# Correlation PSUM banks: the matmul fills, the Activation evacuation and the semaphore counts between them, regrouped from per tile to per bank

A Trainium2 kernel in raw Bass, reviewed for correctness before it was run.

## The reference

~~~python
import numpy as np
import jax
import jax.numpy as jnp
def _softmax(x, axis=-1):
    return jax.nn.softmax(x, axis=axis)
def _gelu(x):
    return jax.nn.gelu(x, approximate=True)
def _silu(x):
    return jax.nn.silu(x)
def _sigmoid(x):
    return jax.nn.sigmoid(x)
def _layernorm(x, axis=-1, eps=1e-05):
    m = jnp.mean(x, axis=axis, keepdims=True)
    v = jnp.var(x, axis=axis, keepdims=True)
    return (x - m) / jnp.sqrt(v + eps)
def _scatter_add(tgt, idx, src, axis=0):
    return tgt.at[idx].add(src)
def _segment_sum(src, seg, n):
    return jax.ops.segment_sum(src, seg, n)
kernel_name = 'mk_flamingo_gated_d1_seqx_r4_828ff6'
def setup_inputs(seed: int=0):
    np.random.seed(seed)
    _w = jnp.asarray
    def _rec_inputs():
        import jax
        import jax.numpy as jnp
        _rk = jax.random.key(seed)
        x = -0.000125 + 0.9999 * jax.random.normal(jax.random.fold_in(_rk, 1), (8, 256, 1024), jnp.float32)
        _lenS = 256 - jax.random.randint(jax.random.fold_in(_rk, 7), (8,), 0, max(1, 256 // 4) + 1, jnp.int32)
        _lenS2 = 256 - jax.random.randint(jax.random.fold_in(_rk, 8), (8,), 0, max(1, 256 // 4) + 1, jnp.int32)
        _ctx_4096P = jax.random.normal(jax.random.fold_in(_rk, 11), (8, 16, 1024), jnp.float32)
        _ctx_4096c = jax.random.dirichlet(jax.random.fold_in(_rk, 511), 0.3 * jnp.ones((16,), jnp.float32), (8, 256))
        _ctx_4096t = jnp.einsum('bsk,bkd->bsd', _ctx_4096c, _ctx_4096P)
        _ctx_4096t = _ctx_4096t * jax.lax.rsqrt(jnp.mean(jnp.square(_ctx_4096t)) + 1e-12) * 0.953939
        ctx_4096 = -1.52775e-05 + 0.999936 * (_ctx_4096t + 0.3 * jax.random.normal(jax.random.fold_in(_rk, 611), (8, 256, 1024), jnp.float32))
        _g = jax.random.normal(jax.random.fold_in(_rk, 9001), (2, 1), jnp.float32)
        _g = jnp.sign(_g) * jnp.maximum(jnp.abs(_g), 1.0) + (_g == 0) * 1.0
        g_xattn = _g[0]
        g_ffn = _g[1]
        return (x, ctx_4096, g_xattn, g_ffn)
    x, ctx_4096, g_xattn, g_ffn = _rec_inputs()
    def _L0_xattn_setup():
        import jax, jax.numpy as jnp
        import numpy as np
        H = 8
        C = 2
        def _autocorrelation(Q, K, V):
            B, L, D = Q.shape
            d = D // H
            q = Q.reshape(B, L, H, d).transpose(0, 2, 1, 3)
            k = K.reshape(B, L, H, d).transpose(0, 2, 1, 3)
            v = V.reshape(B, L, H, d).transpose(0, 2, 1, 3)
            qf = jnp.fft.fft(q, axis=2)
            kf = jnp.fft.fft(k, axis=2)
            corr = jnp.fft.ifft(qf * jnp.conj(kf), axis=2).real
            topk = int(C * np.log(L))
            w, idx = jax.lax.top_k(corr.transpose(0, 1, 3, 2), topk)
            w = jax.nn.softmax(w, axis=-1)
            pos = jnp.arange(L)[:, None]
            out = jnp.zeros_like(v)
            for i in range(topk):
                g = jnp.minimum(idx[:, :, None, :, i] + pos, L - 1)
                out = out + w[:, :, None, :, i] * jnp.take_along_axis(v, g, axis=2)
            return out.transpose(0, 2, 1, 3).reshape(B, L, D)
        key = jax.random.key(seed)
        k1, k2, k3 = jax.random.split(key, 3)
        B, L, D = (16, 128, 1024)
        Q = jax.random.normal(k1, (B, L, D), dtype=jnp.float32)
        K = jax.random.normal(k2, (B, L, D), dtype=jnp.float32)
        V = jax.random.normal(k3, (B, L, D), dtype=jnp.float32)
        return {'Q': Q, 'K': K, 'V': V}
    _L0_xattn_all = _L0_xattn_setup()
    _L0_xattn_in = {k: v for k, v in _L0_xattn_all.items() if k in ()}
    del _L0_xattn_all
    def _L0_ffn_setup():
        import jax, jax.numpy as jnp
        import numpy as np
        B_SZ, S, D_IN, D_OUT = (4, 1024, 1024, 1024)
        E, R = (16, 16)
        key = jax.random.key(seed)
        ks = jax.random.split(key, 6)
        x = jax.random.normal(ks[0], (B_SZ, S, D_IN), dtype=jnp.float32)
        W = jax.random.normal(ks[1], (D_OUT, D_IN), dtype=jnp.float32) * (1.0 / np.sqrt(D_IN))
        b = jax.random.normal(ks[2], (D_OUT,), dtype=jnp.float32) * 0.01
        A = jax.random.normal(ks[3], (E, R, D_IN), dtype=jnp.float32) * (1.0 / np.sqrt(D_IN))
        Bw = jax.random.normal(ks[4], (E, D_OUT, R), dtype=jnp.float32) * (1.0 / np.sqrt(R))
        probs = jax.random.uniform(ks[5], (E,), dtype=jnp.float32)
        probs = probs / jnp.sum(probs)
        return {'x': x, 'W': W, 'b': b, 'A': A, 'B': Bw, 'probs': probs}
    _L0_ffn_all = _L0_ffn_setup()
    _L0_ffn_in = {k: v for k, v in _L0_ffn_all.items() if k in ('W', 'b', 'A', 'B', 'probs')}
    del _L0_ffn_all
    return {'x': x, 'ctx_4096': ctx_4096, 'g_xattn': g_xattn, 'g_ffn': g_ffn, 'L0_ffn_W': _L0_ffn_in['W'], 'L0_ffn_b': _L0_ffn_in['b'], 'L0_ffn_A': _L0_ffn_in['A'], 'L0_ffn_B': _L0_ffn_in['B'], 'L0_ffn_probs': _L0_ffn_in['probs']}
def reference(x, ctx_4096, g_xattn, g_ffn, L0_ffn_W, L0_ffn_b, L0_ffn_A, L0_ffn_B, L0_ffn_probs):
    import jax
    import jax.numpy as jnp
    def _L0_xattn_ref(Q, K, V):
        import jax, jax.numpy as jnp
        import numpy as np
        H = 8
        C = 2
        def _autocorrelation(Q, K, V):
            B, L, D = Q.shape
            d = D // H
            q = Q.reshape(B, L, H, d).transpose(0, 2, 1, 3)
            k = K.reshape(B, L, H, d).transpose(0, 2, 1, 3)
            v = V.reshape(B, L, H, d).transpose(0, 2, 1, 3)
            qf = jnp.fft.fft(q, axis=2)
            kf = jnp.fft.fft(k, axis=2)
            corr = jnp.fft.ifft(qf * jnp.conj(kf), axis=2).real
            topk = int(C * np.log(L))
            w, idx = jax.lax.top_k(corr.transpose(0, 1, 3, 2), topk)
            w = jax.nn.softmax(w, axis=-1)
            pos = jnp.arange(L)[:, None]
            out = jnp.zeros_like(v)
            for i in range(topk):
                g = jnp.minimum(idx[:, :, None, :, i] + pos, L - 1)
                out = out + w[:, :, None, :, i] * jnp.take_along_axis(v, g, axis=2)
            return out.transpose(0, 2, 1, 3).reshape(B, L, D)
        return _autocorrelation(Q, K, V)
    def _L0_ffn_ref(x, W, b, A, B, probs):
        import jax, jax.numpy as jnp
        import numpy as np
        B_SZ, S, D_IN, D_OUT = (4, 1024, 1024, 1024)
        E, R = (16, 16)
        out = jnp.einsum('bsd,od->bso', x, W) + b
        h = jnp.einsum('bsd,erd->bser', x, A)
        contrib = jnp.einsum('bser,e,eor->bso', h, probs, B)
        return out + contrib
    x = x + jnp.tanh(g_xattn[0]) * _L0_xattn_ref(_layernorm(x, axis=-1), ctx_4096, ctx_4096)
    x = x + jnp.tanh(g_ffn[0]) * _L0_ffn_ref(_layernorm(x, axis=-1), L0_ffn_W, L0_ffn_b, L0_ffn_A, L0_ffn_B, L0_ffn_probs)
    return x
_drawn_inputs = setup_inputs
def setup_inputs(seed=0):
    import zlib
    import numpy as np
    out = dict(_drawn_inputs(seed))
    spreads = {}
    factors = {'L0_ffn_b': 8.0}
    for name, (base, spread) in spreads.items():
        noise = np.random.default_rng([zlib.crc32(name.encode()), seed]).standard_normal(out[name].shape)
        drawn = base * np.exp(spread * noise) if base else spread * noise
        out[name] = jnp.asarray(drawn.astype(out[name].dtype))
    for name, factor in factors.items():
        out[name] = (out[name] * factor).astype(out[name].dtype)
    return out
~~~

## The kernel before

This version failed with a data race:

~~~text
PsumBankConflict: PSUM bank conflict (core 0): Activation READ(bank4) and the earlier PE WRITE(bank4) both use PSUM bank 4, partitions 0-31, and nothing orders them: the earlier instruction is PE instruction #10 and engine Activation is only synchronized with PE instructions through #8. Two engines may not access one 2048-byte PSUM bank within the same 32-partition quadrant at the same time, reads included and whether or not their bytes overlap (here partitions 0-127 on PE and 0-127 on Activation): the bank is one single-ported RAM per partition and the hardware does not arbitrate. On trn2 the NEFF runs to completion and NRT reports TRAINIUM_NC_ERROR_TYPE_PSUM_COLLISION (NRT_EXEC_COMPLETED_WITH_ERR, code 1004), a colliding read can return corrupted data and a colliding Activation or DVE write is mostly dropped; measured for every pairing of a PE write, an Activation read or write and a DVE read or write in one block, clean across quadrants and across banks. Order the two with a semaphore wait, or put them on different banks. (neuron-cc's scheduler fences such pairs, in a pass concourse does not run; Tile serializes the accesses to each PSUM bank.)
Prior Instruction I-235 :  PE Matmult out=[dt.float32@bank4_set+256:[[512, 128], [1, 256]]] in=[dt.float32@tab_set+768:[[2178, 128], [1, 256]], dt.float32@corr_im_set+128:[[512, 128], [1, 128]]] start_tensor_calc=False stop_tensor_calc=True tile_size=(128, 128) tile_position=(0, 0)  update:S[c_full]++1
[cut]
~~~

~~~python
from contextlib import ExitStack
import concourse.bass as bass
from concourse import mybir
F32 = mybir.dt.float32
F32R = mybir.dt.float32r
ALU = mybir.AluOpType
ACT = mybir.ActivationFunctionType
P = 128
BATCH, L, D = 8, 256, 1024
HALF = D // 2
UNITS = 2 * BATCH
TILES = HALF // P
KD = D // P
E, R = 16, 16
TOPK = 11
GONE = -3.0e38
EPS = 1e-5
FC, FS, NC, NS = 0, P, 2 * P, 3 * P
CORR_C, CORR_S = 4 * P, 4 * P + L
OUT = 4 * P + 2 * L
IDENT = OUT + 4 * L
MASK, NSIN = IDENT + P, IDENT + P + 1
TABLE = NSIN + 1
T_FILLS = 6
XW_FILLS = 6
P1_STEPS = 6
P2_STEPS = 12
TOP_STEPS = 24
FOLD_STEPS = 4
LN_STEPS = 6
RS_STEPS = 4
FIX_STEPS = 4
RING = 4
def live(v, n):
    return not isinstance(v, int) or 0 <= v < n
def some(v):
    return not isinstance(v, int) or v > 0
def most(v, n):
    return min(v, n) if isinstance(v, int) else v
def apart(eng, turns):
    eng.sem_inc(turns, 1)
def build(nc, x, ctx_kv, v_last, g_attn, g_ffn, W, bias, A, B, probs, table, out):
    with ExitStack() as ctx:
        def sb(name, shape, dt=F32):
            return ctx.enter_context(nc.sbuf_tensor(name, shape, dt))
        def sem(name):
            return ctx.enter_context(nc.semaphore(name))
        tab = sb("tab", [P, TABLE])
        w_hi = sb("w_hi", [P, KD, D], F32R)
        w_lo = sb("w_lo", [P, KD, D], F32R)
        xr = sb("xr", [P, RING, 2, D])
        qh = sb("qh", [P, 2, HALF])
        vt = sb("vt", [P, 2, D])
        vl = sb("vl", [P, D])
        eq, oq, ev, ov = (sb(n, [P, HALF]) for n in ("eq", "oq", "ev", "ov"))
        Qc, Qs, corr_im, prod = (sb(n, [P, HALF]) for n in ("Qc", "Qs", "corr_im", "prod"))
        V = sb("V", [P, 2, 4, HALF])
        Wsp = sb("Wsp", [P, 4, HALF])
        cyc_im, neg_im = sb("cyc_im", [P, HALF]), sb("neg_im", [P, HALF])
        wfold = sb("wfold", [P, 2, HALF])
        corr = sb("corr", [P, TILES, L])
        left = sb("left", [P, TILES, L])
        prob = sb("prob", [P, TILES, L])
        top = sb("top", [P, TILES, 16])
        top_rel = sb("top_rel", [P, TILES, TOPK])
        top_exp = sb("top_exp", [P, TILES, TOPK])
        top_sum, log_sum, exp_bias = (sb(n, [P, TILES]) for n in ("top_sum", "log_sum", "exp_bias"))
        xhat = sb("xhat", [P, D])
        xT_hi = sb("xT_hi", [P, KD, P], F32R)
        xT_lo = sb("xT_lo", [P, KD, P], F32R)
        gbias = sb("gbias", [P, D])
        stage = sb("stage", [P, 2, D])
        stats = [sb(f"stats{n}", [P, 2, 2, 6]) for n in (1, 2)]
        mv = [sb(f"mv{n}", [P, 2, 2]) for n in (1, 2)]
        var_eps = [sb(f"var_eps{n}", [P, 2]) for n in (1, 2)]
        rstd = [sb(f"rstd{n}", [P, 2]) for n in (1, 2)]
        shift = [sb(f"shift{n}", [P, 2]) for n in (1, 2)]
        consts = sb("consts", [P, 5, 2])
        g_in, g_t = sb("g_in", [P, 2]), sb("g_t", [P, 2])
        pr = sb("pr", [P, 2])
        bank = [ctx.enter_context(nc.psum_tensor(f"bank{n}", [P, 512], F32)) for n in range(8)]
        t_ps, xw_ps, c_ps, fo_ps = bank[0:2], bank[2:4], bank[4:6], bank[6:8]
        pB = xr[:, 2, :, :]
        A_sb = [xhat, gbias]
        W_rows = [stage[:, 0, :], stage[:, 1, :], xr[:, 3, 0, :], xr[:, 3, 1, :]]
        ident = tab[:, IDENT:IDENT + P]
        mask = tab[:, MASK:MASK + 1]
        ld_tab, ld_x, ld_v, ld_vl, ld_g = (sem(n) for n in ("ld_tab", "ld_x", "ld_v", "ld_vl", "ld_g"))
        ld_B, ld_A, ld_W, ld_probs, ld_bias = (sem(n) for n in ("ld_B", "ld_A", "ld_W", "ld_probs", "ld_bias"))
        st_out = [sem("st_lo"), sem("st_hi")]
        g_ready, gbias_ready, basis_ready, consts_ready = (sem(n) for n in ("g_ready", "gbias_ready", "basis_ready",
                                                                           "consts_ready"))
        pB_done, prep_full, prep_hi, prep_lo = (sem(n) for n in ("pB_done", "prep_full", "prep_hi", "prep_lo"))
        xw_full, xw_evac, t_full, t_evac = (sem(n) for n in ("xw_full", "xw_evac", "t_full", "t_evac"))
        ft_full, ft_hi, ft_lo, f_full, f_evac = (sem(n) for n in ("ft_full", "ft_hi", "ft_lo", "f_full", "f_evac"))
        o_full, x1_step, c_full, c_evac = (sem(n) for n in ("o_full", "x1_step", "c_full", "c_evac"))
        top_step, top_act, exp_done = (sem(n) for n in ("top_step", "top_act", "exp_done"))
        p1_step, p2_step, nyq1, nyq2, fix_step = (sem(n) for n in ("p1_step", "p2_step", "nyq1", "nyq2", "fix_step"))
        ln_step = [sem("ln1_step"), sem("ln2_step")]
        rs_step = [sem("rs1_step"), sem("rs2_step")]
        qhat_done, fold_step, xhat_done, gb_added = (sem(n) for n in ("qhat_done", "fold_step", "xhat_done",
                                                                     "gb_added"))
        dve_turns, sp_turns = sem("dve_turns"), sem("sp_turns")
        block = ctx.enter_context(nc.Block())
        def x_tile(b, r):
            return xr[:, b & (RING - 1), r, :]
        def x_half(b, r, h):
            return xr[:, b & (RING - 1), r, h * HALF:(h + 1) * HALF]
        def all_slots(eng, slot):
            for i in (-1, 0, 1):
                slot(i, 0)
                slot(i, 1)
            with eng.Fori(2, 7) as i:
                slot(i, 0)
                slot(i, 1)
            for i in (7, 8, 9):
                slot(i, 0)
                slot(i, 1)
        @block.sync
        def _(sp):
            sp.dma_start(xr[:, 0, :, :], x[0]).then_inc(ld_x, 16)
            sp.dma_start(tab[:, :], table).then_inc(ld_tab, 16)
            sp.dma_start(vt[:, :, :], ctx_kv[0]).then_inc(ld_v, 16)
            sp.dma_start(g_in[:, 0:1], g_attn.partition_broadcast(P)).then_inc(ld_g, 16)
            sp.dma_start(g_in[:, 1:2], g_ffn.partition_broadcast(P)).then_inc(ld_g, 16)
            sp.dma_start(vl[:, :], v_last[0].partition_broadcast(P)).then_inc(ld_vl, 16)
            for q in range(2):
                sp.dma_start(pr[:, q:q + 1],
                             probs[q * 8:(q + 1) * 8].unsqueeze(1).broadcast_to((8, R)).unsqueeze(2)
                             ).then_inc(ld_probs, 16)
            sp.dma_start(pB, B.rearrange("(a p) o -> p a o", p=P)).then_inc(ld_B, 16)
            for q in range(2):
                sp.dma_start(A_sb[q][:, :], A.rearrange("e r d -> (e r) d")[q * P:(q + 1) * P]).then_inc(ld_A, 16)
            for q in range(4):
                sp.dma_start(W_rows[q], W[q * P:(q + 1) * P]).then_inc(ld_W, 16)
            sp.wait_ge(ld_x, 16)
            sp.dma_start(xr[:, 1, :, :], x[1]).then_inc(ld_x, 16)
            sp.wait_ge(fold_step, 2 * FOLD_STEPS)
            sp.dma_start(vt[:, :, :], ctx_kv[1]).then_inc(ld_v, 16)
            sp.wait_ge(prep_full, KD)
            for q in range(4):
                sp.dma_start(W_rows[q], W[(4 + q) * P:(5 + q) * P]).then_inc(ld_W, 16)
            def body(i):
                if live(i - 2, BATCH):
                    sp.wait_ge(f_evac, 4 * (i - 2) + 4)
                    sp.dma_start(out[i - 2, 1], x_tile(i - 2, 1)).then_inc(st_out[1], 16)
                if live(i + 1, BATCH):
                    sp.wait_ge(fix_step, FIX_STEPS * (2 * i + 2))
                    sp.wait_ge(ld_vl, 16 * (i + 1))
                    sp.dma_start(vl[:, :], v_last[i + 1].partition_broadcast(P)).then_inc(ld_vl, 16)
                if live(i - 1, BATCH):
                    sp.wait_ge(f_evac, 4 * (i - 1) + 2)
                    sp.dma_start(out[i - 1, 0], x_tile(i - 1, 0)).then_inc(st_out[0], 16)
                if live(i + 2, BATCH):
                    sp.wait_ge(fold_step, FOLD_STEPS * (2 * i + 4))
                    sp.wait_ge(ld_v, 16 * (i + 2))
                    sp.dma_start(vt[:, :, :], ctx_kv[i + 2]).then_inc(ld_v, 16)
                    if not isinstance(i, int) or i >= 2:
                        for r in range(2):
                            sp.wait_ge(st_out[r], 16 * (i - 1))
                    else:
                        sp.wait_ge(prep_full, 2 * KD)
                    sp.wait_ge(ld_x, 16 * (i + 2))
                    apart(sp, sp_turns)
                    sp.dma_start(xr[:, (i + 2) & (RING - 1), :, :], x[i + 2]).then_inc(ld_x, 16)
            body(0)
            sp.dma_start(gbias[:, :], bias.partition_broadcast(P)).then_inc(ld_bias, 16)
            body(1)
            with sp.Fori(2, 6) as i:
                body(i)
            for i in (6, 7, 8, 9):
                body(i)
            for r in range(2):
                sp.wait_ge(st_out[r], 16 * BATCH)
        @block.tensor
        def _(pe):
            mm = nc.tensor.matmul
            pe.wait_ge(ld_tab, 16)
            def prepare_weights(half):
                pe.wait_ge(ld_W, 64 * (half + 1))
                pe.wait_ge(ld_A, 32)
                pe.wait_ge(pB_done, 2)
                for n in range(KD * half, KD * (half + 1)):
                    k, q = n // 2, n % 2
                    if n >= 2:
                        pe.wait_ge(prep_hi, n - 1)
                        pe.wait_ge(prep_lo, n - 1)
                    for a in range(2):
                        mm(fo_ps[q][:, :], A_sb[a][:, k * P:(k + 1) * P], pB[:, a, q * HALF:(q + 1) * HALF],
                           start=(a == 0), stop=False)
                    mm(fo_ps[q][:, :], ident, W_rows[k % 4][:, q * HALF:(q + 1) * HALF],
                       start=False, stop=True).then_inc(prep_full, 1)
            def slot(i, s):
                u = 2 * i + s
                v = u - 1
                if live(v, UNITS):
                    pe.wait_ge(top_step, TOP_STEPS * (v + 1))
                    for f in range(2):
                        if some(v):
                            pe.wait_ge(xw_evac, XW_FILLS * v + f - 1)
                        for t in range(TILES):
                            last = nc.tensor.transpose(xw_ps[f][:, t * P:(t + 1) * P],
                                                       prob[:, t, f * P:(f + 1) * P], ident)
                        last.then_inc(xw_full, 1)
                    for k, (c, f) in enumerate(((FC, 0), (FS, 1), (NC, 1), (NS, 0))):
                        pe.wait_ge(xw_evac, XW_FILLS * v + max(k + 1, f + 1))
                        mm(xw_ps[k % 2][:, :], tab[:, c:c + P], wfold[:, f, :],
                           start=True, stop=True).then_inc(xw_full, 1)
                j = u - 3
                if live(j, UNITS):
                    pe.wait_ge(xhat_done, j + 1)
                    pe.wait_ge(t_evac, most(T_FILLS * (u + 1), T_FILLS * UNITS))
                    if some(j):
                        pe.wait_ge(ft_lo, 2 * j)
                    for f in range(2):
                        for k in range(4):
                            last = nc.tensor.transpose(t_ps[f][:, k * P:(k + 1) * P],
                                                       xhat[:, (4 * f + k) * P:(4 * f + k + 1) * P], ident)
                        last.then_inc(ft_full, 1)
                    pe.wait_ge(x1_step, most(2 * (u - 1), 2 * UNITS))
                    if some(j):
                        pe.wait_ge(f_evac, 2 * j)
                    for k in range(KD):
                        if k % 4 == 0:
                            pe.wait_ge(ft_hi, 2 * j + k // 4 + 1)
                        for wt in (w_hi, w_lo):
                            for q in range(2):
                                mm(fo_ps[q][:, :], xT_hi[:, k, :], wt[:, k, q * HALF:(q + 1) * HALF],
                                   start=(k == 0 and wt is w_hi), stop=False)
                    pe.wait_ge(ft_lo, 2 * j + 2)
                    for q in range(2):
                        for k in range(KD):
                            last = mm(fo_ps[q][:, :], xT_lo[:, k, :], w_hi[:, k, q * HALF:(q + 1) * HALF],
                                      start=False, stop=(k == KD - 1))
                        last.then_inc(f_full, 1)
                if isinstance(u, int) and u in (0, 1):
                    prepare_weights(u)
                v = u + 1
                if live(v, UNITS):
                    pe.wait_ge(fold_step, FOLD_STEPS * (v + 1))
                    if live(j, UNITS):
                        pe.wait_ge(ft_lo, 2 * j + 2)
                    for k, (c, src) in enumerate(((FC, eq), (FS, oq), (FC, ev), (FS, ov), (NC, ov), (NS, ev))):
                        if k >= 2 or some(v):
                            pe.wait_ge(t_evac, T_FILLS * v + k - 1)
                        mm(t_ps[k % 2][:, :], tab[:, c:c + P], src[:, :], start=True, stop=True).then_inc(t_full, 1)
                v = u - 1
                if live(v, UNITS):
                    pe.wait_ge(p2_step, P2_STEPS * (v + 1))
                    pe.wait_ge(nyq2, v + 1)
                    if some(v):
                        pe.wait_ge(x1_step, 2 * v)
                    else:
                        pe.wait_ge(basis_ready, 1)
                        pe.wait_ge(prep_hi, 2 * KD)
                        pe.wait_ge(prep_lo, 2 * KD)
                    if live(j, UNITS):
                        pe.wait_ge(f_evac, 2 * j + 2)
                    for r in range(2):
                        for k, spec in enumerate((Wsp[:, 0, :], cyc_im[:, :], Wsp[:, 2, :], neg_im[:, :])):
                            c = OUT + k * L + r * P
                            last = mm(fo_ps[r][:, :], tab[:, c:c + P], spec, start=(k == 0), stop=(k == 3))
                        last.then_inc(o_full, 1)
                v = u + 1
                if live(v, UNITS):
                    pe.wait_ge(p1_step, P1_STEPS * (v + 1))
                    pe.wait_ge(nyq1, v + 1)
                    if some(v):
                        pe.wait_ge(c_evac, TILES * v)
                    for t in range(TILES):
                        ps = c_ps[t // 2][:, (t % 2) * L:(t % 2 + 1) * L]
                        mm(ps, Qc[:, t * P:(t + 1) * P], tab[:, CORR_C:CORR_C + L], start=True, stop=False)
                        mm(ps, corr_im[:, t * P:(t + 1) * P], tab[:, CORR_S:CORR_S + L],
                           start=False, stop=True).then_inc(c_full, 1)
            all_slots(pe, slot)
        @block.scalar
        def _(act):
            def prepare_weights(half):
                for n in range(KD * half, KD * (half + 1)):
                    k, q = n // 2, n % 2
                    act.wait_ge(prep_full, n + 1)
                    nc.scalar.activation(w_hi[:, k, q * HALF:(q + 1) * HALF], fo_ps[q][:, :],
                                         ACT.Copy, scale=g_t[:, 1:2]).then_inc(prep_hi, 1)
            act.wait_ge(ld_g, 32)
            nc.scalar.activation(g_t[:, :], g_in[:, :], ACT.Tanh).then_inc(g_ready, 1)
            act.preload_act_table_set("natural_log_exp_and_others")
            act.wait_ge(g_ready, 1)
            act.wait_ge(ld_tab, 16)
            nc.scalar.activation(tab[:, OUT:OUT + 4 * L], tab[:, OUT:OUT + 4 * L], ACT.Copy,
                                 scale=g_t[:, 0:1]).then_inc(basis_ready, 1)
            def expert_weights():
                act.wait_ge(ld_probs, 32)
                act.wait_ge(ld_B, 16)
                for a in range(2):
                    nc.scalar.activation(pB[:, a, :], pB[:, a, :], ACT.Copy, scale=pr[:, a:a + 1]
                                         ).then_inc(pB_done, 1)
            def slot(i, s):
                u = 2 * i + s
                if isinstance(u, int) and u == -2:
                    expert_weights()
                v = u - 1
                if live(v, UNITS):
                    for k in range(XW_FILLS):
                        act.wait_ge(xw_full, XW_FILLS * v + k + 1)
                        if k == 2 and some(v):
                            act.wait_ge(o_full, 2 * v)
                        dst = wfold[:, k, :] if k < 2 else Wsp[:, k - 2, :]
                        nc.scalar.activation(dst, xw_ps[k % 2][:, :], ACT.Copy).then_inc(xw_evac, 1)
                j = u - 3
                if live(j, UNITS):
                    for f in range(2):
                        act.wait_ge(ft_full, 2 * j + f + 1)
                        nc.scalar.activation(xT_hi[:, 4 * f:4 * f + 4, :],
                                             t_ps[f][:, :].rearrange("p (k n) -> p k n", k=4),
                                             ACT.Copy).then_inc(ft_hi, 1)
                if live(u, UNITS):
                    act.wait_ge(top_step, TOP_STEPS * u + 13)
                    nc.scalar.activation(top_exp[:, :, :], top_rel[:, :, :], ACT.Exp).then_inc(top_act, 1)
                    act.wait_ge(top_step, TOP_STEPS * u + 19)
                    nc.scalar.activation(log_sum[:, :], top_sum[:, :], ACT.Ln).then_inc(top_act, 1)
                    act.wait_ge(top_step, TOP_STEPS * u + 20)
                    for t in range(TILES):
                        nc.scalar.activation(prob[:, t, :], corr[:, t, :], ACT.Exp,
                                             bias=exp_bias[:, t:t + 1]).then_inc(exp_done, 1)
                if isinstance(u, int) and u in (0, 1):
                    prepare_weights(u)
                v = u + 1
                if live(v, UNITS):
                    h = 1 - s
                    for k in range(T_FILLS):
                        act.wait_ge(t_full, T_FILLS * v + k + 1)
                        if k == 0 and some(v):
                            act.wait_ge(c_full, TILES * v)
                        if k == 2 and some(v - 1):
                            act.wait_ge(p2_step, P2_STEPS * (v - 1))
                        dst = (Qc, Qs)[k][:, :] if k < 2 else V[:, h, k - 2, :]
                        nc.scalar.activation(dst, t_ps[k % 2][:, :], ACT.Copy).then_inc(t_evac, 1)
                w = u + 2
                if live(w, UNITS):
                    act.wait_ge(rs_step[0], RS_STEPS * (i + 2))
                    if some(w):
                        act.wait_ge(fold_step, FOLD_STEPS * w)
                    for r in range(2):
                        nc.scalar.activation(qh[:, r, :], x_half(i + 1, r, s), ACT.Identity,
                                             bias=shift[0][:, r:r + 1],
                                             scale=rstd[0][:, r:r + 1]).then_inc(qhat_done, 1)
                v = u + 1
                if live(v, UNITS):
                    for t in range(TILES):
                        act.wait_ge(c_full, TILES * v + t + 1)
                        nc.scalar.activation(corr[:, t, :], c_ps[t // 2][:, (t % 2) * L:(t % 2 + 1) * L],
                                             ACT.Copy).then_inc(c_evac, 1)
                j = u - 2
                if live(j, UNITS):
                    act.wait_ge(rs_step[1], RS_STEPS * i)
                    if some(j):
                        act.wait_ge(ft_full, 2 * j)
                    nc.scalar.activation(xhat[:, :], x_tile(i - 1, s), ACT.Identity, bias=shift[1][:, s:s + 1],
                                         scale=rstd[1][:, s:s + 1]).then_inc(xhat_done, 1)
            all_slots(act, slot)
        @block.vector
        def _(dve):
            tt = nc.vector.tensor_tensor
            stt = nc.vector.scalar_tensor_tensor
            def layer_stats(b, n):
                step = ln_step[n]
                if some(b):
                    dve.wait_ge(rs_step[n], RS_STEPS * b)
                for r in range(2):
                    for c in range(2):
                        nc.vector.bn_stats(stats[n][:, r, c, :], x_half(b, r, c)).then_inc(step, 1)
                dve.wait_ge(step, LN_STEPS * b + 4)
                apart(dve, dve_turns)
                for r in range(2):
                    nc.vector.bn_aggr(mv[n][:, r, :], stats[n][:, r, :, :]).then_inc(step, 1)
            def slot(i, s):
                u = 2 * i + s
                base = TOP_STEPS * u
                if live(u, UNITS):
                    dve.wait_ge(c_evac, TILES * (u + 1))
                    apart(dve, dve_turns)
                    for t in range(TILES):
                        nc.vector.max(top[:, t, 0:8], corr[:, t, :]).then_inc(top_step, 1)
                    dve.wait_ge(top_step, base + 4)
                    apart(dve, dve_turns)
                    for t in range(TILES):
                        nc.vector.match_replace(left[:, t, :], top[:, t, 0:8], corr[:, t, :], GONE
                                                ).then_inc(top_step, 1)
                    dve.wait_ge(top_step, base + 8)
                    apart(dve, dve_turns)
                    for t in range(TILES):
                        nc.vector.max(top[:, t, 8:16], left[:, t, :]).then_inc(top_step, 1)
                    dve.wait_ge(top_step, base + 12)
                    tt(top_rel[:, :, :], top[:, :, 0:TOPK], top[:, :, 0:1].broadcast_to((P, TILES, TOPK)),
                       ALU.subtract).then_inc(top_step, 1)
                    nc.vector.memset(top[:, :, TOPK:16], GONE).then_inc(top_step, 1)
                    dve.wait_ge(top_step, base + 14)
                    apart(dve, dve_turns)
                    for t in range(TILES):
                        nc.vector.match_replace(left[:, t, :], top[:, t, 8:16], left[:, t, :], GONE
                                                ).then_inc(top_step, 1)
                j = u - 3
                if live(j, UNITS):
                    for f in range(2):
                        dve.wait_ge(ft_hi, 2 * j + f + 1)
                        tt(xT_lo[:, 4 * f:4 * f + 4, :], t_ps[f][:, :].rearrange("p (k n) -> p k n", k=4),
                           xT_hi[:, 4 * f:4 * f + 4, :].bitcast(F32), ALU.subtract).then_inc(ft_lo, 1)
                if live(u, UNITS):
                    dve.wait_ge(top_act, 2 * u + 1)
                    nc.vector.reduce_sum(top_sum[:, :], top_exp[:, :, :], mybir.AxisListType.X
                                         ).then_inc(top_step, 1)
                v = u - 1
                p2 = P2_STEPS * v
                h = 1 - s
                if live(v, UNITS):
                    Vc, Vs, Wc, Ws = V[:, h, 2, :], V[:, h, 3, :], Wsp[:, 2, :], Wsp[:, 3, :]
                    dve.wait_ge(xw_evac, XW_FILLS * (v + 1))
                    dve.wait_ge(fix_step, FIX_STEPS * (v + 1))
                    dve.wait_ge(nyq1, most(u + 1, UNITS))
                    if some(v):
                        dve.wait_ge(o_full, 2 * v)
                    tt(prod[:, :], Vs, Ws, ALU.mult).then_inc(p2_step, 1)
                    tt(neg_im[:, :], Vc, Ws, ALU.mult).then_inc(p2_step, 1)
                if live(u, UNITS):
                    dve.wait_ge(top_act, 2 * u + 2)
                    stt(out=exp_bias[:, :], in0=log_sum[:, :], scalar=-1.0, in1=top[:, :, 0],
                        op0=ALU.mult, op1=ALU.subtract).then_inc(top_step, 1)
                if live(v, UNITS):
                    tt(Ws, Vs, Wc, ALU.mult).then_inc(p2_step, 1)
                    tt(Wc, Vc, Wc, ALU.mult).then_inc(p2_step, 1)
                    dve.wait_ge(p2_step, p2 + 3)
                    tt(neg_im[:, :], neg_im[:, :], Ws, ALU.subtract).then_inc(p2_step, 1)
                    dve.wait_ge(p2_step, p2 + 4)
                    tt(Wc, prod[:, :], Wc, ALU.add).then_inc(p2_step, 1)
                    Vc, Vs, Wc, Ws = V[:, h, 0, :], V[:, h, 1, :], Wsp[:, 0, :], Wsp[:, 1, :]
                    tt(prod[:, :], Vs, Ws, ALU.mult).then_inc(p2_step, 1)
                    tt(cyc_im[:, :], Vc, Ws, ALU.mult).then_inc(p2_step, 1)
                    tt(Ws, Vs, Wc, ALU.mult).then_inc(p2_step, 1)
                    tt(Wc, Vc, Wc, ALU.mult).then_inc(p2_step, 1)
                    dve.wait_ge(p2_step, p2 + 9)
                    tt(cyc_im[:, :], cyc_im[:, :], Ws, ALU.subtract).then_inc(p2_step, 1)
                    dve.wait_ge(p2_step, p2 + 10)
                    stt(out=Wc, in0=prod[:, :], scalar=mask, in1=Wc, op0=ALU.mult, op1=ALU.add
                        ).then_inc(p2_step, 1)
                if live(u, UNITS):
                    for f in range(2):
                        dve.wait_ge(exp_done, TILES * u + 2 * f + 2)
                        stt(out=left[:, 2 * f:2 * f + 2, :], in0=left[:, 2 * f:2 * f + 2, :], scalar=0.95 * GONE,
                            in1=prob[:, 2 * f:2 * f + 2, :], op0=ALU.is_le, op1=ALU.mult).then_inc(top_step, 1)
                    dve.wait_ge(top_step, base + 22)
                    for f, op in enumerate((ALU.add, ALU.subtract)):
                        tt(prob[:, :, f * P:(f + 1) * P], left[:, :, 0:P], left[:, :, L - 1:P - 1:-1],
                           op).then_inc(top_step, 1)
                if live(j, UNITS):
                    b, r = (i - 2, 1) if s == 0 else (i - 1, 0)
                    dve.wait_ge(gb_added, j + 1)
                    for q in range(2):
                        dve.wait_ge(f_full, 2 * j + q + 1)
                        tt(x_half(b, r, q), x_half(b, r, q), fo_ps[q][:, :], ALU.add).then_inc(f_evac, 1)
                if isinstance(u, int) and u in (0, 1):
                    for n in range(KD * u, KD * (u + 1)):
                        k, q = n // 2, n % 2
                        dve.wait_ge(prep_hi, n + 1)
                        stt(out=w_lo[:, k, q * HALF:(q + 1) * HALF], in0=fo_ps[q][:, :],
                            scalar=g_t[:, 1:2], in1=w_hi[:, k, q * HALF:(q + 1) * HALF].bitcast(F32),
                            op0=ALU.mult, op1=ALU.subtract).then_inc(prep_lo, 1)
                if s == 0 and live(i + 1, BATCH):
                    dve.wait_ge(ld_x, 16 * (i + 2))
                    layer_stats(i + 1, 0)
                v = u + 1
                if live(v, UNITS):
                    p1 = P1_STEPS * v
                    Kc, Ks = V[:, h, 0, :], V[:, h, 1, :]
                    if isinstance(u, int) and u == -1:
                        dve.wait_ge(ld_tab, 16)
                    dve.wait_ge(t_evac, T_FILLS * v + 4)
                    if some(u):
                        dve.wait_ge(nyq2, u)
                    tt(prod[:, :], Qs[:, :], Ks, ALU.mult).then_inc(p1_step, 1)
                    tt(corr_im[:, :], Qc[:, :], Ks, ALU.mult).then_inc(p1_step, 1)
                    tt(Qs[:, :], Qs[:, :], Kc, ALU.mult).then_inc(p1_step, 1)
                    tt(Qc[:, :], Qc[:, :], Kc, ALU.mult).then_inc(p1_step, 1)
                    dve.wait_ge(p1_step, p1 + 3)
                    tt(corr_im[:, :], corr_im[:, :], Qs[:, :], ALU.subtract).then_inc(p1_step, 1)
                    dve.wait_ge(p1_step, p1 + 4)
                    stt(out=Qc[:, :], in0=prod[:, :], scalar=mask, in1=Qc[:, :], op0=ALU.mult, op1=ALU.add
                        ).then_inc(p1_step, 1)
                w = u + 2
                if live(w, UNITS):
                    if some(w):
                        dve.wait_ge(t_full, T_FILLS * w)
                    dve.wait_ge(ld_v, 16 * (i + 2))
                    kv = [vt[:, r, s * HALF:(s + 1) * HALF] for r in range(2)]
                    tt(ev[:, :], kv[0], kv[1], ALU.add).then_inc(fold_step, 1)
                    tt(ov[:, :], kv[0], kv[1], ALU.subtract).then_inc(fold_step, 1)
                    dve.wait_ge(qhat_done, 2 * (w + 1))
                    tt(eq[:, :], qh[:, 0, :], qh[:, 1, :], ALU.add).then_inc(fold_step, 1)
                    tt(oq[:, :], qh[:, 0, :], qh[:, 1, :], ALU.subtract).then_inc(fold_step, 1)
                v = u - 1
                if live(v, UNITS):
                    b = i - 1 if s == 0 else i
                    for r in range(2):
                        dve.wait_ge(o_full, 2 * v + r + 1)
                        tt(x_half(b, r, h), x_half(b, r, h), fo_ps[r][:, :], ALU.add).then_inc(x1_step, 1)
                if s == 0 and live(i - 1, BATCH):
                    dve.wait_ge(x1_step, 4 * i)
                    layer_stats(i - 1, 1)
            all_slots(dve, slot)
        @block.gpsimd
        def _(pool):
            ptt = nc.gpsimd.tensor_tensor
            for c, value in enumerate((-0.5, EPS, -1.0, float(L), 1.0)):
                nc.gpsimd.memset(consts[:, c, :], value).then_inc(consts_ready, 1)
            pool.wait_ge(consts_ready, 5)
            minus_half, eps, minus_one, steps = (consts[:, c, :] for c in range(4))
            one_row = consts[0:1, 4, 0:1].broadcast_to((1, HALF))
            def row_scales(b, n):
                step, done = rs_step[n], RS_STEPS * b
                pool.wait_ge(ln_step[n], LN_STEPS * (b + 1))
                ptt(var_eps[n][:, :], mv[n][:, :, 1], eps, ALU.add).then_inc(step, 1)
                pool.wait_ge(step, done + 1)
                ptt(rstd[n][:, :], var_eps[n][:, :], minus_half, ALU.pow).then_inc(step, 1)
                pool.wait_ge(step, done + 2)
                ptt(shift[n][:, :], mv[n][:, :, 0], rstd[n][:, :], ALU.mult).then_inc(step, 1)
                pool.wait_ge(step, done + 3)
                ptt(shift[n][:, :], shift[n][:, :], minus_one, ALU.mult).then_inc(step, 1)
            def slot(i, s):
                u = 2 * i + s
                v = u - 1
                if live(v, UNITS):
                    pool.wait_ge(p2_step, P2_STEPS * (v + 1))
                    ptt(cyc_im[0:1, :], prod[0:1, :], one_row, ALU.mult).then_inc(nyq2, 1)
                if s == 0 and live(i + 1, BATCH):
                    if some(i + 1):
                        pool.wait_ge(qhat_done, 4 * (i + 1))
                    row_scales(i + 1, 0)
                v = u + 1
                if live(v, UNITS):
                    h = 1 - s
                    b = i if s == 0 else i + 1
                    cols = slice(h * HALF, (h + 1) * HALF)
                    fix = FIX_STEPS * v
                    pool.wait_ge(p1_step, P1_STEPS * (v + 1))
                    ptt(corr_im[0:1, :], prod[0:1, :], one_row, ALU.mult).then_inc(nyq1, 1)
                    pool.wait_ge(ld_vl, 16 * (b + 1))
                    ptt(vl[0:1, cols], vl[0:1, cols], steps[0:1, 0:1].broadcast_to((1, HALF)), ALU.mult).then_inc(fix_step, 1)
                    pool.wait_ge(fix_step, fix + 1)
                    ptt(V[0:1, h, 0, :], V[0:1, h, 0, :], vl[0:1, cols], ALU.add).then_inc(fix_step, 1)
                    pool.wait_ge(fix_step, fix + 2)
                    ptt(vl[:, cols], vl[:, cols], tab[:, NSIN:NSIN + 1].broadcast_to((P, HALF)), ALU.mult).then_inc(fix_step, 1)
                    pool.wait_ge(fix_step, fix + 3)
                    pool.wait_ge(t_evac, T_FILLS * (v + 1))
                    ptt(V[:, h, 3, :], V[:, h, 3, :], vl[:, cols], ALU.add).then_inc(fix_step, 1)
                if s == 0 and live(i - 1, BATCH):
                    if some(i - 1):
                        pool.wait_ge(xhat_done, 2 * (i - 1))
                    row_scales(i - 1, 1)
                j = u - 2
                if live(j, UNITS):
                    if isinstance(j, int) and j == 0:
                        pool.wait_ge(ld_bias, 16)
                        pool.wait_ge(g_ready, 1)
                        ptt(gbias[:, :], gbias[:, :], g_t[:, 1:2].broadcast_to((P, D)), ALU.mult).then_inc(gbias_ready, 1)
                        pool.wait_ge(gbias_ready, 1)
                    pool.wait_ge(xhat_done, j + 1)
                    ptt(x_tile(i - 1, s), x_tile(i - 1, s), gbias[:, :], ALU.add).then_inc(gb_added, 1)
            all_slots(pool, slot)
def constants():
    import numpy as np
    f = np.arange(P)
    n = f + 0.5
    sine_f = f.copy()
    sine_f[0] = P
    odd = (2 * f + 1) * np.pi / L
    t = np.arange(L)
    rows = np.concatenate([t[:P], t[:P - 1:-1]])
    cos, sin = 2 * np.cos(2 * np.pi * np.outer(f, t) / L), -2 * np.sin(2 * np.pi * np.outer(f, t) / L)
    cos[0], sin[0] = 1.0, (-1.0) ** t
    scale = 1.0 / L
    parts = [
        np.cos(2 * np.pi * np.outer(n, f) / L), np.sin(2 * np.pi * np.outer(n, sine_f) / L),
        np.cos(np.outer(n, odd)), np.sin(np.outer(n, odd)),
        cos * scale, sin * scale,
        cos[:, rows] * scale / 2, sin[:, rows] * scale / 2,
        np.cos(np.outer(odd, rows)) * scale, -np.sin(np.outer(odd, rows)) * scale,
        np.eye(P), (f > 0)[:, None], (-1.0 / np.sin(odd / 2) / np.where(f == 0, L, 1))[:, None],
    ]
    return np.ascontiguousarray(np.concatenate(parts, axis=1).astype(np.float32))
def kernel(**inputs):
    import numpy as np
    import concourse.bacc as bacc
    from concourse.bass_utils import run_bass_kernel_spmd
    def paired(a):
        return np.ascontiguousarray(np.stack([a[:, :P], a[:, :P - 1:-1]], axis=2))
    data = {k: np.asarray(v) for k, v in inputs.items()}
    arrays = {
        "x": paired(data["x"]), "ctx": paired(data["ctx_4096"]),
        "v_last": np.ascontiguousarray(data["ctx_4096"][:, L - 1, :]),
        "g_xattn": data["g_xattn"], "g_ffn": data["g_ffn"], "W": data["L0_ffn_W"].T, "b": data["L0_ffn_b"],
        "A": data["L0_ffn_A"],
        "B": data["L0_ffn_B"].transpose(0, 2, 1).reshape(E * R, D), "probs": data["L0_ffn_probs"], "table": constants(),
    }
    arrays = {f"in_{k}": np.ascontiguousarray(v) for k, v in arrays.items()}
    nc = bacc.Bacc("TRN2", target_bir_lowering=False, num_devices=1)
    args = [nc.dram_tensor(k, v.shape, mybir.dt.from_np(v.dtype), kind="ExternalInput").ap()
            for k, v in arrays.items()]
    out = nc.dram_tensor("out", (BATCH, 2, P, D), F32, kind="ExternalOutput").ap()
    build(nc, *args, out)
    r = run_bass_kernel_spmd(nc, [arrays], core_ids=[0])
    got = r.results[0]["out"]
    return np.concatenate([got[:, 0], got[:, 1, ::-1]], axis=1)
~~~

## The change

Each of the two correlation banks holds two 256-column tiles, and the evacuation used to start on one tile while TensorE was still filling the other tile of that bank. The change makes the bank the unit of hand-off. PE fills both tiles of a bank and increments `c_full` once. ScalarE then copies the whole bank with one activation and increments `c_evac` once. Every wait on the two semaphores is rescaled from four per unit to two.

~~~diff
--- before.py
+++ after.py
@@ -265,14 +265,16 @@
                 if live(v, UNITS):
                     pe.wait_ge(p1_step, P1_STEPS * (v + 1))
                     pe.wait_ge(nyq1, v + 1)
                     if some(v):
-                        pe.wait_ge(c_evac, TILES * v)
-                    for t in range(TILES):
-                        ps = c_ps[t // 2][:, (t % 2) * L:(t % 2 + 1) * L]
-                        mm(ps, Qc[:, t * P:(t + 1) * P], tab[:, CORR_C:CORR_C + L], start=True, stop=False)
-                        mm(ps, corr_im[:, t * P:(t + 1) * P], tab[:, CORR_S:CORR_S + L],
-                           start=False, stop=True).then_inc(c_full, 1)
+                        pe.wait_ge(c_evac, 2 * v)
+                    for n in range(2):
+                        for t in (2 * n, 2 * n + 1):
+                            ps = c_ps[n][:, (t % 2) * L:(t % 2 + 1) * L]
+                            mm(ps, Qc[:, t * P:(t + 1) * P], tab[:, CORR_C:CORR_C + L], start=True, stop=False)
+                            last = mm(ps, corr_im[:, t * P:(t + 1) * P], tab[:, CORR_S:CORR_S + L],
+                                      start=False, stop=True)
+                        last.then_inc(c_full, 1)
             all_slots(pe, slot)
         @block.scalar
         def _(act):
             def prepare_weights(half):
@@ -329,9 +331,9 @@
                     h = 1 - s
                     for k in range(T_FILLS):
                         act.wait_ge(t_full, T_FILLS * v + k + 1)
                         if k == 0 and some(v):
-                            act.wait_ge(c_full, TILES * v)
+                            act.wait_ge(c_full, 2 * v)
                         if k == 2 and some(v - 1):
                             act.wait_ge(p2_step, P2_STEPS * (v - 1))
                         dst = (Qc, Qs)[k][:, :] if k < 2 else V[:, h, k - 2, :]
                         nc.scalar.activation(dst, t_ps[k % 2][:, :], ACT.Copy).then_inc(t_evac, 1)
@@ -345,11 +347,12 @@
                                              bias=shift[0][:, r:r + 1],
                                              scale=rstd[0][:, r:r + 1]).then_inc(qhat_done, 1)
                 v = u + 1
                 if live(v, UNITS):
-                    for t in range(TILES):
-                        act.wait_ge(c_full, TILES * v + t + 1)
-                        nc.scalar.activation(corr[:, t, :], c_ps[t // 2][:, (t % 2) * L:(t % 2 + 1) * L],
+                    for n in range(2):
+                        act.wait_ge(c_full, 2 * v + n + 1)
+                        nc.scalar.activation(corr[:, 2 * n:2 * n + 2, :],
+                                             c_ps[n][:, :].rearrange("p (t l) -> p t l", t=2),
                                              ACT.Copy).then_inc(c_evac, 1)
                 j = u - 2
                 if live(j, UNITS):
                     act.wait_ge(rs_step[1], RS_STEPS * i)
@@ -376,9 +379,9 @@
             def slot(i, s):
                 u = 2 * i + s
                 base = TOP_STEPS * u
                 if live(u, UNITS):
-                    dve.wait_ge(c_evac, TILES * (u + 1))
+                    dve.wait_ge(c_evac, 2 * (u + 1))
                     apart(dve, dve_turns)
                     for t in range(TILES):
                         nc.vector.max(top[:, t, 0:8], corr[:, t, :]).then_inc(top_step, 1)
                     dve.wait_ge(top_step, base + 4)
~~~

## The check

The check is the build for the chip, then a run in the instruction-level simulator with its race detector on. The run must end, and the outputs must be finite and agree with the reference within bounds. The ways it can end:

A. it passes
B. a data race: two accesses to the same memory (SBUF, PSUM or DRAM) that nothing orders, a PSUM bank conflict among them
C. a semaphore race: a wait that different increments can meet, or an increment or clear that is not ordered with a wait and can change what the wait sees
D. deadlock or hang: instructions wait on each other for ever, whether the build finds the cycle, the simulator stops, or the run times out
E. NaN or inf turns up in an output or on the way
F. wrong values: finite, but they differ from the reference by more than the check allows
G. a read of memory that was never written or still holds another tile's data, or an access out of bounds
H. the build refuses the kernel: no space, an operand or instruction that the hardware rules do not allow, or a check of the builder such as low-precision accumulation
I. the chip stops the program with an error

## The review, before the run

**Changed banks (`c_ps`, banks 4 and 5).** PE writes four matmuls into a bank, and only the last carries `last.then_inc(c_full, 1)`. PE completes in order, so ACT's `act.wait_ge(c_full, 2 * v + n + 1)` covers the whole bank. While ACT reads bank 4, PE can only be in bank 5. PE refills after `pe.wait_ge(c_evac, 2 * v)`, when both banks of unit v-1 are evacuated. The second tile's `start=True` clears the bank's written bits, but the first tile's pair is already complete, so no sum is lost.

**Counts.** Both semaphores rise by 2 per unit, to 32 over 16 units.
- The other users are `act.wait_ge(c_full, 2 * v)` before `Qc` is overwritten and `dve.wait_ge(c_evac, 2 * (u + 1))`. No `TILES` multiple is left on either semaphore.
- `exp_done` keeps its own four per unit.
- The static slots and `Fori(2, 7)` use the same formulas.

**Shapes.** `corr[:, 2 * n:2 * n + 2, :]` and the rearranged bank are both [128, 2, 256] fp32. This is the same form as the existing `xT_hi` copy.

**`corr` reuse.** ACT overwrites `corr` after waiting for `TOP_STEPS * u + 13`. DVE's last read of `corr` is step 8. ACT's own Exp reads come earlier in its queue, and its `c_full` wait follows them through `exp_done` and `p1_step`. Safe.

**Other banks.** The earlier run stopped in unit 0, so the later slots need their own check.
- `t_ps`: fill k waits for `T_FILLS * v + k - 1`. The FFN transposes wait for all evacuations and for `ft_lo`. DVE reads only after ACT, through `ft_hi`. Safe.
- `xw_ps`: the waits `XW_FILLS * v + max(k + 1, f + 1)` cover both bank reuse and `wfold`. Safe.
- `fo_ps`: the order is prepare, output, FFN. It is fenced by `prep_hi`/`prep_lo`, `x1_step` and `f_evac`. At u=3 the FFN waits for `x1_step` 4, then the output of unit 2 waits for `f_evac` 2. Safe.

**SBUF reuse.**
- `prod` is shared by p1, p2 and Pool. `nyq1` and `nyq2` fence it. At u=0, where the `nyq2` wait is skipped, the chain `t_evac` ← `c_full` ← `nyq1` closes it.
- `V` alternates by unit parity behind `P2_STEPS * (v - 1)`.
- `Wsp`, `cyc_im` and `neg_im` wait for `o_full` 2v.
- `xhat`, `gbias` and ring slots 2 and 3 double as weight staging. They are released by `prep_full` 16.

**Progress.** Each wait in slot u points to an earlier slot or to an earlier stage of slot u. SP body i needs nothing later than slot 2i+1, and its loads are used from slot 2i+1 or 2i+2. No cycle found.

**Numerics.** The mathematics is untouched. GONE stays finite, and the Ln argument is at least 1 because the largest relative exponent is 0.

**Least trusted place: SP's store semaphore `st_out[0]`.** In body 2, `out[0, 0]` was issued in body 1 and `out[1, 0]` has just been issued. Both increment `st_out[0]` by 16. Then `sp.wait_ge(st_out[r], 16 * (i - 1))` asks for 16 out of 32.

The following `x[4]` load overwrites the ring slot that `out[0, 0]` reads. The Trainium skill's page "DMA: Bandwidth & Descriptors" says that two DMAs in flight on one semaphore can fill each other's count. `st_out[1]` is exact, with one issued and one awaited.

The stores are a full batch apart, so values should be right in practice. A checker that treats DMA completions as unordered could still report this wait. The `x`, `ctx_kv` and `v_last` loads are serialized, for example by `sp.wait_ge(ld_x, 16 * (i + 2))`, and the waits on the other loads ask for every load issued by then, so this is the only such wait. The forecast rests on the wide separation and on both stores sharing SP's queue.

Chances: A 0.50, B 0.10, C 0.29, D 0.02, E 0.01, F 0.04, G 0.01, H 0.02, I 0.01.

Forecast: A

## The result

The version failed with a data race.

~~~text
RaceCondition: Single-core race (core 0)
WRITE(Wsp) without proper synchronization with prior op READ(Wsp) which is DVE instruction #89, but this WRITE is only synchronized with DVE instructions through #87.
Prior Instruction I-2125 : DVE TensorTensor out=[dt.float32@neg_im_set:[[512, 128], [1, 512]]] in=[dt.float32@V_set+1024:[[4096, 128], [1, 512]], dt.float32@Wsp_set+1536:[[2048, 128], [1, 512]]] op=AluOpType.mult  update:S[p2_step]++1
Current Instruction I-2128 : DVE TensorTensor out=[dt.float32@Wsp_set+1536:[[2048, 128], [1, 512]]] in=[dt.float32@V_set+1536:[[4096, 128], [1, 512]], dt.float32@Wsp_set+1024:[[2048, 128], [1, 512]]] op=AluOpType.mult  update:S[p2_step]++1
~~~

## The repair

A later version passed the same check. Against the failing version:

~~~diff
--- before.py
+++ after.py
@@ -416,34 +416,37 @@
                 p2 = P2_STEPS * v
                 h = 1 - s
                 if live(v, UNITS):
-                    Vc, Vs, Wc, Ws = V[:, h, 2, :], V[:, h, 3, :], Wsp[:, 2, :], Wsp[:, 3, :]
+                    nVc, nVs, nWc, nWs = V[:, h, 2, :], V[:, h, 3, :], Wsp[:, 2, :], Wsp[:, 3, :]
+                    cVc, cVs, cWc, cWs = V[:, h, 0, :], V[:, h, 1, :], Wsp[:, 0, :], Wsp[:, 1, :]
                     dve.wait_ge(xw_evac, XW_FILLS * (v + 1))
                     dve.wait_ge(fix_step, FIX_STEPS * (v + 1))
                     dve.wait_ge(nyq1, most(u + 1, UNITS))
                     if some(v):
                         dve.wait_ge(o_full, 2 * v)
-                    tt(prod[:, :], Vs, Ws, ALU.mult).then_inc(p2_step, 1)
-                    tt(neg_im[:, :], Vc, Ws, ALU.mult).then_inc(p2_step, 1)
+                    tt(prod[:, :], nVs, nWs, ALU.mult).then_inc(p2_step, 1)
+                    tt(neg_im[:, :], nVc, nWs, ALU.mult).then_inc(p2_step, 1)
                 if live(u, UNITS):
                     dve.wait_ge(top_act, 2 * u + 2)
                     stt(out=exp_bias[:, :], in0=log_sum[:, :], scalar=-1.0, in1=top[:, :, 0],
                         op0=ALU.mult, op1=ALU.subtract).then_inc(top_step, 1)
                 if live(v, UNITS):
-                    tt(Ws, Vs, Wc, ALU.mult).then_inc(p2_step, 1)
-                    tt(Wc, Vc, Wc, ALU.mult).then_inc(p2_step, 1)
-                    dve.wait_ge(p2_step, p2 + 3)
-                    tt(neg_im[:, :], neg_im[:, :], Ws, ALU.subtract).then_inc(p2_step, 1)
+                    tt(cyc_im[:, :], cVc, cWs, ALU.mult).then_inc(p2_step, 1)
+                    dve.wait_ge(p2_step, p2 + 2)
+                    tt(nWs, nVs, nWc, ALU.mult).then_inc(p2_step, 1)
                     dve.wait_ge(p2_step, p2 + 4)
-                    tt(Wc, prod[:, :], Wc, ALU.add).then_inc(p2_step, 1)
-                    Vc, Vs, Wc, Ws = V[:, h, 0, :], V[:, h, 1, :], Wsp[:, 0, :], Wsp[:, 1, :]
-                    tt(prod[:, :], Vs, Ws, ALU.mult).then_inc(p2_step, 1)
-                    tt(cyc_im[:, :], Vc, Ws, ALU.mult).then_inc(p2_step, 1)
-                    tt(Ws, Vs, Wc, ALU.mult).then_inc(p2_step, 1)
-                    tt(Wc, Vc, Wc, ALU.mult).then_inc(p2_step, 1)
+                    tt(nWc, nVc, nWc, ALU.mult).then_inc(p2_step, 1)
+                    tt(neg_im[:, :], neg_im[:, :], nWs, ALU.subtract).then_inc(p2_step, 1)
+                    dve.wait_ge(p2_step, p2 + 5)
+                    tt(nWc, prod[:, :], nWc, ALU.add).then_inc(p2_step, 1)
+                    dve.wait_ge(p2_step, p2 + 7)
+                    tt(prod[:, :], cVs, cWs, ALU.mult).then_inc(p2_step, 1)
+                    dve.wait_ge(p2_step, p2 + 8)
+                    tt(cWs, cVs, cWc, ALU.mult).then_inc(p2_step, 1)
                     dve.wait_ge(p2_step, p2 + 9)
-                    tt(cyc_im[:, :], cyc_im[:, :], Ws, ALU.subtract).then_inc(p2_step, 1)
+                    tt(cWc, cVc, cWc, ALU.mult).then_inc(p2_step, 1)
+                    tt(cyc_im[:, :], cyc_im[:, :], cWs, ALU.subtract).then_inc(p2_step, 1)
                     dve.wait_ge(p2_step, p2 + 10)
-                    stt(out=Wc, in0=prod[:, :], scalar=mask, in1=Wc, op0=ALU.mult, op1=ALU.add
+                    stt(out=cWc, in0=prod[:, :], scalar=mask, in1=cWc, op0=ALU.mult, op1=ALU.add
                         ).then_inc(p2_step, 1)
                 if live(u, UNITS):
                     for f in range(2):
@@ -481,7 +484,9 @@
                         dve.wait_ge(nyq2, u)
                     tt(prod[:, :], Qs[:, :], Ks, ALU.mult).then_inc(p1_step, 1)
                     tt(corr_im[:, :], Qc[:, :], Ks, ALU.mult).then_inc(p1_step, 1)
+                    dve.wait_ge(p1_step, p1 + 1)
                     tt(Qs[:, :], Qs[:, :], Kc, ALU.mult).then_inc(p1_step, 1)
+                    dve.wait_ge(p1_step, p1 + 2)
                     tt(Qc[:, :], Qc[:, :], Kc, ALU.mult).then_inc(p1_step, 1)
                     dve.wait_ge(p1_step, p1 + 3)
                     tt(corr_im[:, :], corr_im[:, :], Qs[:, :], ALU.subtract).then_inc(p1_step, 1)
~~~

## Which parts matter

Each of these was run through the same check:

- only the part of the repair at lines 484 to 485 (from `tt(Qs[:, :], Qs[:, :], Kc, ALU.mult).then_inc(p1_step, 1)`) of the failing version: failed with a data race, as before
- the repair without its part at lines 484 to 485 (from `tt(Qs[:, :], Qs[:, :], Kc, ALU.mult).then_inc(p1_step, 1)`) of the failing version: passed the check

## Why

**The fault.** It lies in the vector engine's second product block, which the change did not touch. There `Ws` names `Wsp[:, 3, :]`, which is `Wsp_set+1536` in the message:

- `tt(neg_im[:, :], Vc, Ws, ALU.mult)` reads `Ws` (p2 step 2).
- `stt(out=exp_bias[:, :], ...)` follows, after `dve.wait_ge(top_act, 2 * u + 2)`.
- `tt(Ws, Vs, Wc, ALU.mult)` overwrites `Ws` (p2 step 3).

Nothing waits for `p2_step` to reach `p2 + 2` between the read and the write. The first wait on `p2_step` in the block is `dve.wait_ge(p2_step, p2 + 3)`, which is too late. This is an unordered write after read on one engine.

**The numbers.** Vector instructions, leaving out the bare `sem_inc` of `apart`, count as follows:

- u=-2: 6 statistics and 4 folds, 10.
- u=-1: 6 products and 4 folds, 20 in total.
- u=0: 24 top-k steps, 8 `w_lo`, 6 statistics, 6 products and 4 folds, 68 in total.
- u=1: 18 top-k steps, then `reduce_sum` as #87, `prod` as #88, `neg_im` as #89, `exp_bias` as #90 and the flagged write as #91.

The operand `V_set+1024` agrees: it is h=0, so s=1.

"Only synchronized through #87" also follows. The `top_act` wait is met by the Ln on ScalarE, which waited for `TOP_STEPS * u + 19`, the `reduce_sum`. That indirect path stops two instructions short of the reader.

**Why it appeared now.** The version before stopped on the bank 4 conflict at PE #10, in unit 0's correlation, before u=1. The regrouped `c_full` and `c_evac` code let the run go further and is kept by the passing version.

**The same pattern nearby.** The old block has four more writes after reads without a wait. Two are the in-place products `tt(Wc, Vc, Wc, ALU.mult)` (steps 4 and 10), which follow the reads of `Wc` in steps 3 and 9. The other two are not in place:

- `tt(prod[:, :], Vs, Ws, ALU.mult)` (step 7) follows the read of `prod` in step 6.
- The second `tt(Ws, Vs, Wc, ALU.mult)` (step 9) follows the read of that `Ws` in step 8.

**The repair.** The wait that orders the flagged pair is `dve.wait_ge(p2_step, p2 + 2)` before `tt(nWs, nVs, nWc, ALU.mult)`. It is met only when step 2 has completed. The waits `p2 + 7` and `p2 + 8` do the same for `prod` and `cWs`, and `p2 + 4` and `p2 + 9` for the in-place writes of `nWc` and `cWc`. `p2 + 5` keeps the sum behind the product it reads, after the renumbering. These are real orderings, so they cure the race.

Moving `cyc_im` up to step 3 puts independent work before a wait. The renaming to `nVc`, `cVc` and so on lets the two halves be interleaved.

The two `p1_step` waits are not needed for the check. Alone they failed as before, and the repair without them passed.

**Not settled.** The p2 part was run only as a whole, so a version with just the `p2 + 2` wait, or with that plus `p2 + 7` and `p2 + 8`, is not run. No run shows why the checker accepts the p1 writes of `Qs` and `Qc`, which also follow unwaited reads with one instruction between. One visible difference is that those writes read the same buffer in place, while `tt(Ws, Vs, Wc, ...)` does not read `Ws`.

## On a chip

Nothing shown settles harm on a chip. The Trainium skill's page "VectorE: DVE Perf Modes" measures stale data for a same-engine read after write without a semaphore, gone once one Vector instruction stands between; it measures no write after read. For the flagged pair `exp_bias` stands between, and the pages describe the Vector queue as strict FIFO, so the checker's objection may be the only effect there.

## The review in hindsight

The step that fell short, though true as far as it goes, is the line "`Wsp`, `cyc_im` and `neg_im` wait for `o_full` 2v." That wait orders ScalarE and the vector engine against PE's reads of the previous unit. It says nothing of the vector engine rewriting `Wsp` inside one unit.

The same holds for "`nyq1` and `nyq2` fence it" about `prod`, which step 7 overwrites straight after step 6 has read it. Order within the vector engine was taken for granted there and not checked.

The code gave the clue. The kernel waits on the engine's own counter before dependent operations, as in `dve.wait_ge(p2_step, p2 + 3)`. Listing the reads and writes of the twelve p2 steps against the four waits at `p2 + 3`, `p2 + 4`, `p2 + 9` and `p2 + 10` shows steps 3, 7 and 9 uncovered, and the in-place steps 4 and 10 as well.

The place least trusted, `st_out[0]`, was not the fault. The repair leaves every SP line alone and the later version passed, so the 0.29 on C rested on something this check accepts.

The review was right that the regrouped banks and counts are sound, and right that the earlier run stopped in unit 0 and later slots needed their own check. It then applied that check mainly between engines.

## What to carry to other kernels

When the version before stopped early, treat every line beyond that point as never checked, even if the change leaves it alone. For each buffer that one engine both reads and rewrites in a chain, find the wait, on that engine's own semaphore or through another engine, that covers the last reader; for the flagged pair program order did not satisfy this race detector, even with an instruction between. Of the waiting engine's own instructions, a wait on another engine's semaphore covers only those that the other engine had itself waited for, directly or through a further engine, so count how far it reaches.
